# A change to a kernel

A Trainium2 kernel in raw Bass. Each change is traced through the code before it is run; then its result is given, and at the end why.

## The inputs

From the reference program:

~~~python
kernel_name = 'mk_seq_postln_d2_jaxref_r8_b3e881'
~~~

The reference program's inputs, by name, type and shape:

~~~text
L0_attn_x: float32 [16, 256, 128]
L0_attn_time_maa_x: float32 [1, 1, 128]
L0_attn_time_maa_w: float32 [1, 1, 128]
L0_attn_time_maa_k: float32 [1, 1, 128]
L0_attn_time_maa_v: float32 [1, 1, 128]
L0_attn_time_maa_r: float32 [1, 1, 128]
L0_attn_time_maa_g: float32 [1, 1, 128]
L0_attn_time_maa_w1: float32 [128, 160]
L0_attn_time_maa_w2: float32 [5, 32, 128]
L0_attn_time_decay: float32 [1, 1, 128]
L0_attn_time_decay_w1: float32 [128, 64]
L0_attn_time_decay_w2: float32 [64, 128]
L0_attn_W_r: float32 [128, 128]
L0_attn_W_k: float32 [128, 128]
L0_attn_W_v: float32 [128, 128]
L0_attn_W_g: float32 [128, 128]
L0_attn_W_o: float32 [128, 128]
L0_attn_ln_w: float32 [128]
L0_attn_ln_b: float32 [128]
L0_ffn_gate_w: float32 [8, 128]
L0_ffn_w1: float32 [8, 128, 512]
L0_ffn_b1: float32 [8, 512]
L0_ffn_w2: float32 [8, 512, 128]
L0_ffn_b2: float32 [8, 128]
L1_attn_Wq: float32 [128, 128]
L1_attn_Wk: float32 [128, 128]
L1_attn_Wv: float32 [128, 128]
L1_attn_cwq: float32 [128, 4]
L1_attn_cwk: float32 [128, 4]
L1_attn_cwv: float32 [128, 4]
L1_attn_Wb: float32 [128, 4]
L1_attn_Wid: float32 [128, 128]
L1_attn_alpha_id: float32 [4]
L1_attn_firs: float32 [4, 32, 3]
L1_attn_firl: float32 [4, 32, 63]
L1_attn_gW1: float32 [144, 128]
L1_attn_gb1: float32 [128]
L1_attn_gW2: float32 [128, 4]
L1_attn_gb2: float32 [4]
L1_attn_log_temp: float32 [4, 4]
L1_attn_floor_param: float32 [4, 4]
L1_attn_conv_res_logit: float32 [4]
L1_attn_o_norm_w: float32 [32]
L1_attn_Wo: float32 [128, 128]
L1_ffn_gate_w: float32 [128, 8]
L1_ffn_gate_b: float32 [8]
L1_ffn_w1: float32 [8, 128, 512]
L1_ffn_b1: float32 [8, 512]
L1_ffn_w2: float32 [8, 512, 128]
L1_ffn_b2: float32 [8, 128]
~~~

## The kernel

This version passes the check below. Parts that the changes do not touch are left out, as marked.

~~~python
# ... lines 1 to 3 stand in the diff
from concourse import mybir
F32 = mybir.dt.float32
U32 = mybir.dt.uint32
I32 = mybir.dt.int32
ALU = mybir.AluOpType
ACT = mybir.ActivationFunctionType
AX_X = mybir.AxisListType.X
P = 128
SEQ = 256
NSEQ = 16
TOK = NSEQ * SEQ
GT = 4
GTOK = GT * P
# ... lines 17 to 22 stand in the diff
    def restart(self, eng):
        eng.sem_clear(self.sem)
        self.n = 0
    def mark(self, ins):
        ins.then_inc(self.sem, 1)
        self.n += 1
        return self.n
def shape_constants():
    p = np.arange(P)
    c = {}
    c["ident"] = np.eye(P)
# ... lines 34 to 53 left out
def constant_columns():
    at, where = 0, {}
# ... lines 56 to 59 left out
def stream_rows(sp, x_rows, o_rows, xt, xo, s_x, s_xo, s_out):
    one = lambda rows, n: rows[bass.ds(n, 1)].rearrange("g p t c -> (g p) t c")
    def group(n, b, more, first=False):
# ... lines 63 to 66 left out
        sp.wait_ge(s_xo, n + 1)
        sp.dma_start(one(o_rows, n), xo[b][:]).then_inc(s_out, 16)
    sp.dma_start(xt[0][:], one(x_rows, 0)).then_inc(s_x[0], 16)
    group(0, 0, True, first=True)
# ... lines 71 to 76 left out
def lion_stage(nc, sem, x_in, x_out, w, consts):
    where, ncon = constant_columns()
    D_MIX, D_DECAY, NF = 32, 64, 5
# ... lines 80 to 82 left out
    with ctx:
        def sb(name, shape, dt=F32):
            return ctx.enter_context(nc.sbuf_tensor("a_" + name, shape, dt))
        def bank(name, shape=(P, GTOK)):
            return ctx.enter_context(nc.psum_tensor("a_" + name, list(shape), F32))
        con = sb("con", [P, ncon])
# ... lines 89 to 95 stand in the diff
        wT = sb("wT", [P, 5, P])
        lnwb = sb("lnwb", [P, 2])
        eps = sb("eps", [P, 2])
        xt = [sb(f"xt{i}", [P, GT, P]) for i in range(2)]
        xr = [sb(f"xr{i}", [P, GT, P]) for i in range(2)]
# ... lines 101 to 103 left out
        xin = sb("xin", [P, GTOK])
        hid1 = sb("hid1", [P, GTOK])
        hid2 = sb("hid2", [D_MIX, GTOK])
        xf = [sb(f"xf{i}", [P, GTOK]) for i in range(NF)]
# ... lines 108 to 110 left out
        E = sb("E", [P, 2, GTOK])
        ex = sb("ex", [P, 2, 2, GTOK])
        rk = [sb(f"rk{i}", [P, 4, GTOK]) for i in range(2)]
        kx = sb("kx", [P, 2, GTOK // 32, 4, 32])
        vx = [sb(f"vx{i}", [P, GTOK // 32, P]) for i in range(2)]
        vt = sb("vt", [P, GT, P])
# ... lines 117 to 127 stand in the diff
        z = sb("z", [P, GT, P])
        bst = sb("bst", [P, GT, 6])
        mv = sb("mv", [P, GT, 2])
        sdv = sb("sdv", [P, GT])
        rsv = sb("rsv", [P, GT])
        xo = [sb(f"xo{i}", [P, GT, P]) for i in range(2)]
        S4 = bank("scores", (P, 4, GTOK))
        Y = bank("y_bank")[:, :]
        X0, X1, X2 = [bank(f"free{i}")[:, :] for i in range(3)]
        s_w, s_zero = sem("lion_weights_in"), sem("lion_constants_set")
# ... lines 138 to 140 left out
        s_h, s_ht, s_mm = sem("lion_mix_hidden"), sem("lion_mix_tanh"), sem("lion_mix_factors")
        s_xf, s_hd, s_hdt = sem("lion_factor_inputs"), sem("lion_decay_hidden"), sem("lion_decay_tanh")
        s_wd, s_ew = sem("lion_decay_logits"), sem("lion_decay_exp")
        s_nf, s_ex = sem("lion_running_sums"), sem("lion_decay_factors")
        s_rk, s_g, s_gs = sem("lion_r_k_projected"), sem("lion_gate_projected"), sem("lion_gate_silu")
        s_v, s_vt = sem("lion_v_projected"), sem("lion_v_rows")
        s_vxp, s_vx = sem("lion_v_chunks_projected"), sem("lion_v_chunks")
        s_kd, s_ktp, s_kt = sem("lion_keys_scaled"), sem("lion_keys_transposed"), sem("lion_key_rows")
# ... lines 149 to 155 stand in the diff
        s_dve, s_act = sem("lion_vector_steps"), sem("lion_scalar_steps")
        block = ctx.enter_context(nc.Block())
        def steps(eng, step):
            step(0, 0, 0, True, False)
# ... lines 160 to 164 left out
        def _(sp):
            one = lambda rows, n: rows[bass.ds(n, 1)].rearrange("g p t c -> (g p) t c")
            sp.dma_start(xt[0][:], one(x_rows, 0)).then_inc(s_x[0], 16)
            loads = [(con[:], consts), (maa[:], w["maa"]), (maa_w1[:], w["maa_w1"]),
                     (dec_w1[:], w["dec_w1"]), (dec_w2[:], w["dec_w2"]), (decay[:], w["decay"]),
# ... lines 170 to 179 stand in the diff
            def step(n, b, first=False, more=True):
                if more:
                    sp.wait_ge(s_T, n + 1)
                    sp.dma_start(xt[b][:], one(x_rows, n + 2)).then_inc(s_x[b], 16)
                if not first:
                    sp.wait_ge(s_out, 16 * n)
                sp.wait_ge(s_xo, n + 1)
                sp.dma_start(one(o_rows, n), xo[b][:]).then_inc(s_out, 16)
                if more:
                    sp.dma_start(xr[b][:], one(x_rows, n + 2)).then_inc(s_xr[b], 16)
# ... lines 190 to 195 left out
            step(NG - 1, 1, more=False)
            sp.wait_ge(s_out, 16 * NG)
        NW = 16 * (8 + NF)
        @block.tensor
# ... lines 200 to 227 stand in the diff
                    pe.wait_ge(s_xf, NF * k + 5)
                    for t in range(GT):
                        i = mm(X1[:, t * P:(t + 1) * P], xf[2][:, t * P:(t + 1) * P], wT[:, 2, :],
                               start=True, stop=True)
                    i.then_inc(s_v, 1)
                    pe.wait_ge(s_hdt, k + 1)
                    mm(X0, dec_w2[:], hdec[:], start=True, stop=True).then_inc(s_wd, 1)
                elif slot in (5, 6):
                    pe.wait_ge(s_vt, k + 1)
                    for h in ((0, 1), (2, 3))[slot - 5]:
                        if h >= 2:
                            pe.wait_ge(s_vx, 4 * k + h - 1)
                        for c in range(4):
                            i = mm((X2, X1)[h % 2][:, c * P:(c + 1) * P], C["repeat"][:, c * P:(c + 1) * P],
                                   vt[:, h, :], start=True, stop=True)
                        i.then_inc(s_vxp, 1)
                    if slot == 5:
                        pe.wait_ge(s_ew, k + 1)
                        mm(X0, wT[:, 3, :], xf[4][:], start=True, stop=True).then_inc(s_g, 1)
                else:
                    pe.wait_ge(s_vx, 4 * k + 4)
                    mm(X1, wT[:, 1, :], xf[1][:], start=True, stop=True)
                    mm(X2, wT[:, 0, :], xf[3][:], start=True, stop=True).then_inc(s_rk, 1)
            def turn_keys(k, b):
                pe.wait_ge(s_gs, k + 1)
                pe.wait_ge(s_kd, k + 1)
                for t in range(GT):
                    i = nc.tensor.transpose(X0[:, t * P:(t + 1) * P],
                                            rk[b][:, 1 + 2 * (t % 2), t * P:(t + 1) * P], C["ident"])
                i.then_inc(s_ktp, 1)
            def states(k):
                pe.wait_ge(s_kt, k + 1)
                for t in range(GT):
                    i = mm(X1[:, t * P:(t + 1) * P], kt[:, t ^ 1, :], vt[:, t ^ 1, :], start=True, stop=True)
                i.then_inc(s_stp, 1)
# ... lines 263 to 290 stand in the diff
                for m in range(2 * GT):
                    t, h = m // 2, m % 2
                    if m % 4 == 0:
                        pe.wait_ge(s_kx, 4 * n + 2 * (m // 4) + 2)
                    if m:
                        pe.wait_ge(s_ata, 8 * n + m)
                    for q in (2 * h, 2 * h + 1):
                        o = (q % 2) * 160
                        for g in range(4):
                            rows = slice(32 * g, 32 * g + 32)
                            mm(S4[:, g, o + 32:o + 160], kx[rows, 0, 4 * t + q].rearrange("p h j -> p (h j)"),
                               rk[b][rows, 0, t * P:(t + 1) * P],
                               start=True, stop=True, skip_group_check=True)
                        for g in range(4):
                            rows = slice(32 * g, 32 * g + 32)
                            i = mm(S4[:, g, o:o + 32 * q + 32], kx[rows, 1, 4 * t + q].rearrange("p h j -> p (h j)"),
# ... lines 307 to 313 stand in the diff
                    if not last:
                        next_group(m, n + 1, 1 - b, r, first=first)
# ... lines 316 to 336 stand in the diff
            nc.gpsimd.memset(xp[:, :, 0:1], 0.0).then_inc(s_zero, 1)
            nc.gpsimd.memset(xp[:, :, SEQ + 1:SEQ + 2], 0.0).then_inc(s_zero, 1)
# ... lines 339 to 345 stand in the diff
                for h in range(4):
                    i = op(kx[:, 1, 8 * half:8 * half + 8, h, :],
                           rk[b][:, 3, half * 256:half * 256 + 256].rearrange("p (c j) -> p c j", j=32),
                           ACT.Copy, scale=C["heads4"][:, h:h + 1])
                i.then_inc(s_kx, 1)
            def next_group(slot, k, b):
                if slot == 0:
                    act.wait_ge(s_T, k + 1)
                    op(xp[:, :, 1:SEQ + 1], X0.rearrange("p (s t) -> p s t", s=GSEQ), ACT.Copy).then_inc(s_xp, 1)
# ... lines 355 to 361 stand in the diff
                elif slot == 4:
                    act.wait_ge(s_v, k + 1)
                    op(vt[:].rearrange("p t c -> p (t c)"), X1, ACT.Copy).then_inc(s_vt, 1)
                    act.wait_ge(s_wd, k + 1)
                    op(ew[:], X0, ACT.Exp, bias=decay[:, 0:1]).then_inc(s_ew, 1)
                elif slot == 5:
                    act.wait_ge(s_nf, k + 1)
                    op(ex[:, 0, :, :], E[:], ACT.Exp).then_inc(s_ex, 1)
# ... lines 370 to 384 stand in the diff
                    act.wait_ge(s_sc, 8 * n + m + 1)
                    op(at[m % 2][:].rearrange("p g q k -> p g (q k)"), S4[:, :, 0:320], ACT.Copy).then_inc(s_ata, 1)
                    if m == 1:
# ... lines 388 to 417 stand in the diff
            def then(ins):
                dve.wait_ge(s_dve, own.mark(ins))
            def spread(half, b):
                for h in range(4):
                    i = v.tensor_scalar(kx[:, 0, 8 * half:8 * half + 8, h, :],
                                        rk[b][:, 1, half * 256:half * 256 + 256].rearrange("p (c j) -> p c j", j=32),
                                        C["heads4"][:, h:h + 1], None, ALU.mult)
                i.then_inc(s_kx, 1)
            def factor(f, k):
                dve.wait_ge(s_mm, NF * k + f + 1)
                u = (nb, xin)[f % 2]
                then(v.scalar_tensor_tensor(u[:], (X0, X1, X2, X0, X1)[f], maa[:, 1 + f:2 + f], dx[:], ALU.add, ALU.mult))
                v.tensor_tensor(seqs(xf[f][:]), seqs(u[:]), x3, ALU.add).then_inc(s_xf, 1)
            def next_group(slot, k, b):
                if slot == 0:
                    dve.wait_ge(s_xp, k + 1)
                    then(v.tensor_tensor(seqs(nb[:]), xp[:, :, 0:SEQ], xp[:, :, 2:SEQ + 2], ALU.add))
                    then(v.scalar_tensor_tensor(seqs(dx[:]), seqs(nb[:]), 0.5, x3, ALU.mult, ALU.subtract))
                    v.scalar_tensor_tensor(seqs(xin[:]), seqs(dx[:]), maa[:, 0:1], x3, ALU.mult, ALU.add
                                           ).then_inc(s_xin, 1)
                elif slot == 2:
                    for f in range(3):
                        factor(f, k)
                elif slot == 3:
                    for f in (3, 4):
                        factor(f, k)
                elif slot == 4:
                    dve.wait_ge(s_ew, k + 1)
                    for s in range(GSEQ):
                        r = slice(s * SEQ, (s + 1) * SEQ)
                        i = own.mark(v.tensor_tensor_scan(E[:, 0, r], ones[:], ew[:, r], 0.0, ALU.mult, ALU.add))
                    dve.wait_ge(s_dve, i)
                    then(v.tensor_tensor(E[:, 1, :], E[:, 0, :], ew[:], ALU.subtract))
                    then(v.tensor_copy(mid[:].rearrange("p (d s) -> p d s", d=2),
                                       E[:].rearrange("p d (s t) -> p d s t", s=GSEQ)[:, :, :, SEQ // 2]))
# ... lines 453 to 463 stand in the diff
                                        C["vhead"].unsqueeze(1).broadcast_to([P, 4, P]), ALU.mult).then_inc(s_vx, 1)
# ... lines 465 to 474 stand in the diff
                                C["same8"].unsqueeze(1).broadcast_to([P, GT, P]), ALU.mult).then_inc(s_st, 1)
# ... lines 476 to 482 stand in the diff
                for t in range(GT):
                    i = v.bn_aggr(mv[:, t, :], bst[:, t, :])
                i.then_inc(s_z, 1)
            def norm(n, b, first=False):
                dve.wait_ge(s_lsd, n + 1)
                if not first:
                    dve.wait_ge(s_out, 16 * n)
                for t in range(GT):
                    i = v.tensor_scalar(xo[b][:, t, :], z[:, t, :], mv[:, t, 0:1], rsv[:, t:t + 1],
                                        ALU.subtract, ALU.mult)
                i.then_inc(s_xo, 1)
            def step(n, b, r, first, last):
                own.restart(dve)
                for m in range(2 * GT):
                    t, h = m // 2, m % 2
                    dve.wait_ge(s_ata, 8 * n + m + 1)
                    for q in (2 * h, 2 * h + 1):
# ... lines 500 to 522 stand in the diff
            spread(0, 0)
            state_mask(0, 0)
            steps(dve, step)
            own.restart(dve)
            sums(NG - 1, 1, NG // 2 - 1)
            norm(NG - 1, 1)
NE, FC = 8, 4
RT = TOK // P
# ... lines 531 to 533 left out
def moe_stage(nc, sem, tag, x_in, x_out, xs_rows, ys_rows, w, consts, topk, act_fn, gate_bias):
    where, ncon = constant_columns()
    NT = expert_tiles(topk)
    ctx = ExitStack()
    with ctx:
        def sb(name, shape, dt=F32):
            return ctx.enter_context(nc.sbuf_tensor(f"{tag}_{name}", shape, dt))
        k = {"C": {}, "sem": sem, "tag": tag, "NT": NT, "topk": topk}
# ... lines 542 to 549 left out
        k["slot"] = [sb(f"slot{i}", [P, RT], U32) for i in range(topk)]
        k["expert"] = sb("expert", [1, NT], I32)
        k["y"] = [sb(f"y{i}", [P, RT, P]) for i in range(topk)]
        k["s_w"] = sem(f"{tag}_weights_in")
# ... lines 554 to 556 left out
def moe_route(nc, k, x_in, xs_rows, w, consts, gate_bias):
    sem, tag, NT, topk, C, X, top, slot = (k[n] for n in ("sem", "tag", "NT", "topk", "C", "X", "top", "slot"))
    x_tiles = x_in.rearrange("(t p) c -> p t c", p=P)
    ctx = ExitStack()
    with ctx:
        def sb(name, shape, dt=F32):
            return ctx.enter_context(nc.sbuf_tensor(f"{tag}r_{name}", shape, dt))
# ... lines 564 to 585 left out
        s_w, s_c, s_set = k["s_w"], s("constants_in"), s("constants_set")
        s_x = [s(f"rows_in_{i}") for i in range(4)]
        s_zero, s_T, s_xT, s_lg, s_sh, s_pr = s("zeros_out"), s("transposed"), s("channel_major"), s("logits"), s("logits_shifted"), s("exps")
        s_pick, s_cnt, s_slot, s_sc, s_dve = s("picks"), s("counts"), s("slots"), s("scattered"), s("vector_steps")
# ... lines 590 to 592 left out
        def _(sp):
# ... lines 594 to 602 left out
            for rows in xs_rows:
                flat = rows.rearrange("(p j) c -> p (j c)", p=P)
                for q in range(4):
                    n = LT * P // 4
                    sp.dma_start(flat[:, q * n:(q + 1) * n], zero[:]).then_inc(s_zero, 16)
            for e in range(NE):
                sp.dma_start(k["w1"][:, e, 0:FC * P], w["w1"][:, e].rearrange("p f c -> p (f c)")).then_inc(s_w, 16)
                sp.dma_start(k["w2"][:, e], w["w2"][:, e]).then_inc(s_w, 16)
            sp.dma_start(k["w1"][:, :, FC * P:], w["b1"]).then_inc(s_w, 16)
            sp.dma_start(k["b2"][:].rearrange("p e c -> p (e c)"),
                         w["b2"].rearrange("e c -> (e c)").unsqueeze(0).broadcast_to([P, NE * P])).then_inc(s_w, 16)
        @block.gpsimd
        def _(pool):
# ... lines 616 to 620 left out
            pool.wait_ge(s_zero, 64 * topk)
# ... lines 622 to 627 left out
        def _(pe):
# ... lines 629 to 640 left out
                    i = nc.tensor.transpose(B[g % 2][:, t * P:(t + 1) * P], X[:, g * GT + t, :], C["ident"])
# ... lines 642 to 648 left out
            mm(B[0][:, 0:RT * NL], C["ones"], picks, start=True, stop=True).then_inc(s_cnt, 1)
        @block.scalar
        def _(act):
            op = nc.scalar.activation
            for g in range(NG):
# ... lines 654 to 656 left out
                op(xT[g % 2][:], B[g % 2], ACT.Copy).then_inc(s_xT, 1)
            act.wait_ge(s_sh, 1)
            op(pr[:], lg[:], ACT.Exp).then_inc(s_pr, 1)
        @block.vector
        def _(dve):
            v = nc.vector
            own = Steps(s_dve)
            def then(ins):
                dve.wait_ge(s_dve, own.mark(ins))
# ... lines 666 to 675 left out
            v.tensor_tensor(lg[:], lg[:], per_tile(mx[:]), ALU.subtract).then_inc(s_sh, 1)
# ... lines 677 to 682 left out
            dve.wait_ge(s_dve, i)
            for t in range(RT):
                i = own.mark(v.max_index(idx[:, t, :], top[:, t, :], pr[:, t, :]))
            dve.wait_ge(s_dve, i)
# ... lines 687 to 697 left out
            sums = run[1]
# ... lines 699 to 704 left out
            for i in range(topk):
                own_pairs = slice(i * NE, (i + 1) * NE)
                starts = base[1][:, i, 3:3 + NE]
                at = own.mark(v.scalar_tensor_tensor(place[:, :, own_pairs], starts.unsqueeze(1).broadcast_to([P, RT, NE]),
                                                     float(P), sums[:, 15:15 + RT, own_pairs], ALU.mult, ALU.add))
            dve.wait_ge(s_dve, at)
            then(v.tensor_tensor(place[:], place[:], by_pair(B[3][:, 0:RT * NL]), ALU.add))
            for i in range(topk):
# ... lines 713 to 715 left out
                v.tensor_copy(slot[i][:], pf[i][:]).then_inc(s_slot, 1)
# ... lines 717 to 722 left out
def moe_experts(nc, k, xs_rows, ys_rows, act_fn):
    sem, tag, NT, C, w1, w2, b2, expert = (k[n] for n in ("sem", "tag", "NT", "C", "w1", "w2", "b2", "expert"))
    NI, NI1 = NT // 8, LT // 8
    topk, X, slot, y = (k[n] for n in ("topk", "X", "slot", "y"))
# ... lines 727 to 729 left out
    with ctx:
        def sb(name, shape, dt=F32):
            return ctx.enter_context(nc.sbuf_tensor(f"{tag}e_{name}", shape, dt))
# ... lines 733 to 742 left out
        s_T, s_xT, s_cur, s_up, s_h, s_dn, s_y = s("tile_transposed"), s("tile_channel_major"), s("tile_weights"), s("up"), s("hidden"), s("down"), s("results")
        s_sc, s_y0 = s("second_choices_scattered"), s("first_results_in")
        s_w = k["s_w"]
# ... lines 746 to 770 left out
        def _(sp):
            one = lambda rows, g, b: rows[bass.ds(g, 1), b].rearrange("g p t c -> (g p) t c")
            def body(g, last, i):
                for b in range(2):
                    done = g * 8 + 4 * b + 4
                    if not last:
# ... lines 777 to 780 left out
                        rows = one(xs_tiles[i + 1], 0, b) if ends else one(xs_tiles[i], g + 1 - i * NI1, b)
                        sp.dma_start(xs[b][:], rows).then_inc(s_in[b], 16)
                    sp.wait_ge(s_y, done)
# ... lines 784 to 790 left out
        def _(pe):
            mm = nc.tensor.matmul
            def turn(g, u):
                if u % 4 == 0:
                    pe.wait_ge(s_in[u // 4], g * 16 + 16)
                nc.tensor.transpose(BT[u % 2][:, 0:P], xs[u // 4][:, u % 4, :], C["ident"]).then_inc(s_T, 1)
            def down(j, u, e):
                pe.wait_ge(s_h, j + 1)
# ... lines 799 to 803 left out
            pe.wait_ge(s_w, NW)
# ... lines 805 to 826 left out
        def _(act):
            op = nc.scalar.activation
            def body(g, last, i):
                for u in range(8):
# ... lines 831 to 833 left out
                    for f in range(FC):
                        i = op(h[u % 2][:, f, :], BU[u % 2][:, f * P:(f + 1) * P], act_fn,
                               bias=cur[u % 2][:, FC * P + f:FC * P + f + 1])
                    i.then_inc(s_h, 1)
            rounds(act, body)
        @block.vector
        def _(dve):
# ... lines 841 to 849 left out
            def result(j, u, g):
# ... lines 851 to 854 left out
                v.tensor_tensor(ys[u // 4][:, u % 4, :], BY[u % 2][:, 0:P],
                                b2[:, bass.ds(e, 1), :].rearrange("p e c -> p (e c)"), ALU.add).then_inc(s_y, 1)
            dve.wait_ge(s_w, NW)
# ... lines 858 to 871 left out
def moe_combine(nc, k, ys_rows, x_out):
    sem, tag, topk, X, top, slot = (k[n] for n in ("sem", "tag", "topk", "X", "top", "slot"))
    o_tiles = x_out.rearrange("(g t p) c -> g p t c", t=GT, p=P)
    ctx = ExitStack()
    with ctx:
        def sb(name, shape, dt=F32):
            return ctx.enter_context(nc.sbuf_tensor(f"{tag}c_{name}", shape, dt))
        eps = sb("eps", [P, 1])
        y = k["y"]
        bst = sb("bst", [P, RT, 6])
        mv = sb("mv", [P, RT, 2])
        sdv = sb("sdv", [P, RT])
        rsv = sb("rsv", [P, RT])
        def s(name):
            return sem(f"{tag}_{name}")
        s_set, s_y = s("eps_set"), [s(f"results_in_{g}") for g in range(NG)]
        s_z, s_sd, s_o, s_out, s_dve = s("sum_stats"), s("sum_deviation"), s("rows_ready"), s("rows_out"), s("combine_steps")
        block = ctx.enter_context(nc.Block())
        @block.gpsimd
        def _(pool):
            nc.gpsimd.memset(eps[:], LN_EPS).then_inc(s_set, 1)
            for g in range(NG):
                for t in range(g * GT, g * GT + GT):
                    nc.gpsimd.indirect_dma_start(y[topk - 1][:, t, :], None, ys_rows[topk - 1],
                                                 bass.IndirectOffsetOnAxis(ap=slot[topk - 1][:, t:t + 1], axis=0)
                                                 ).then_inc(s_y[g], 16)
        @block.vector
        def _(dve):
            v = nc.vector
            own = Steps(s_dve)
            def finish(g):
                dve.wait_ge(s_sd, g + 1)
                r = slice(g * GT, g * GT + GT)
                dve.wait_ge(s_dve, own.mark(v.reciprocal(rsv[:, r], sdv[:, r])))
# ... lines 906 to 908 left out
            for g in range(NG):
                tiles = range(g * GT, g * GT + GT)
                dve.wait_ge(s_y[g], 16 * GT)
                for i in range(topk):
                    for t in tiles:
                        at = own.mark(v.scalar_tensor_tensor(X[:, t, :], y[i][:, t, :], top[:, t, i:i + 1], X[:, t, :],
                                                             ALU.mult, ALU.add))
                    dve.wait_ge(s_dve, at)
                for t in tiles:
                    at = own.mark(v.bn_stats(bst[:, t, :], X[:, t, :]))
                dve.wait_ge(s_dve, at)
                for t in tiles:
                    i = v.bn_aggr(mv[:, t, :], bst[:, t, :])
                i.then_inc(s_z, 1)
# ... lines 923 to 926 left out
        def _(act):
            act.wait_ge(s_set, 1)
            for g in range(NG):
                r = slice(g * GT, g * GT + GT)
                act.wait_ge(s_z, g + 1)
                nc.scalar.activation(sdv[:, r], mv[:, r, 1], ACT.Sqrt, bias=eps[:, 0:1]).then_inc(s_sd, 1)
# ... lines 933 to 939 left out
def delta_project(nc, sem, keep, x_in, v_rows, s_rows, w, consts):
# ... lines 941 to 945 left out
    with ctx:
        def sb(name, shape, dt=F32):
            return ctx.enter_context(nc.sbuf_tensor("c_" + name, shape, dt))
        con = sb("con", [P, ncon])
        C = {k: con[:, a:b] for k, (a, b) in where.items()}
# ... lines 951 to 954 left out
        eps = sb("eps", [P, 1])
# ... lines 956 to 962 left out
        sq = [sb(f"sq{i}", [P, GTOK]) for i in range(2)]
        sd = [sb(f"sd{i}", [P, GTOK]) for i in range(2)]
# ... lines 965 to 975 left out
        s_w, s_set, s_x, s_out = s("weights_in"), s("constants_set"), [s("rows_in_0"), s("rows_in_1")], s("rows_out")
        s_T, s_xT, s_p, s_pad, s_beta = s("transposed"), s("channel_major"), s("projected"), s("padded"), s("beta")
        s_cv, s_act, s_sq, s_ss, s_sd = s("convolved"), s("silu"), s("squared"), s("square_sums"), s("norms")
        s_n, s_kq, s_hs, s_keep = s("normalized"), s("score_operands"), s("head_rows"), s("kept")
        s_sc, s_m, s_fir, s_tp, s_rows = s("scores"), s("scores_masked"), s("short_fir"), s("value_rows"), s("value_rows_copied")
        s_ln, s_dve = s("logarithms"), s("vector_steps")
# ... lines 982 to 990 left out
        def _(sp):
            for b in range(2):
                sp.dma_start(xt[b][:], one(x_tiles, b)).then_inc(s_x[b], 16)
            for dst, src in [(con[:], consts), (wqkv[:], w["wqkv"]), (wb[:], w["wb"]), (taps[:], w["taps"]),
                             (fir[:], w["firs"])]:
                sp.dma_start(dst, src).then_inc(s_w, 16)
# ... lines 997 to 1010 left out
        def _(pe):
            mm = nc.tensor.matmul
            pe.wait_ge(s_w, 80)
# ... lines 1014 to 1016 left out
                    i = nc.tensor.transpose(B[0][:, t * P:(t + 1) * P], xt[b][:, t, :], C["ident"])
# ... lines 1018 to 1024 left out
            def step(n, b, r, first, last):
                if not first:
                    pe.wait_ge(s_m, 2 * n)
                for k in range(2):
                    pe.wait_ge(s_sq, 2 * n + k + 1)
# ... lines 1030 to 1034 left out
                    i = nc.tensor.transpose(B[7][:, t * P:(t + 1) * P], vs[:, t // 2, o:o + P], C["ident"])
# ... lines 1036 to 1040 left out
                for c in range(GTOK // 32):
                    for h in range(4):
                        rows = slice(32 * h, 32 * h + 32)
# ... lines 1044 to 1051 left out
                    i = nc.tensor.transpose(B[7][:, t * P:(t + 1) * P], fa[0][:, t * P:(t + 1) * P], C["ident"])
# ... lines 1053 to 1117 left out
        def _(dve):
            v = nc.vector
            own = Steps(s_dve)
# ... lines 1121 to 1124 left out
            def then(ins):
                dve.wait_ge(s_dve, own.mark(ins))
# ... lines 1127 to 1134 left out
            def step(n, b, r, first, last):
# ... lines 1136 to 1140 left out
                for j in range(1, 4):
                    for k in range(3):
                        dve.wait_ge(s_dve, tap[k])
                        ins = v.scalar_tensor_tensor(seqs(cv[k][j % 2][:]), pad[k][:, :, j:SEQ + j], taps[:, k, j:j + 1],
# ... lines 1145 to 1175 left out
def delta_invert(nc, sem, keep, long_fir, v_rows, w, consts):
    where, ncon = constant_columns()
    NT, GC = TOK // P, 16
# ... lines 1179 to 1182 left out
    with ctx:
        def sb(name, shape, dt=F32):
            return ctx.enter_context(nc.sbuf_tensor("i_" + name, shape, dt))
        con = sb("con", [P, ncon])
        C = {k: con[:, a:b] for k, (a, b) in where.items()}
# ... lines 1188 to 1197 left out
        s_w, s_v, s_toe = s("constants_in"), s("values_in"), [s("toeplitz_in_0"), s("toeplitz_in_1")]
        s_fir, s_fc, s_ft, s_long = s("fir"), s("fir_copied"), s("fir_transposed"), s("fir_rows")
        s_at, s_M, s_done, s_ut, s_U, s_dve = s("chunks_transposed"), s("chunk_rows"), s("inverted"), s("back_transposed"), s("kept"), s("vector_steps")
# ... lines 1201 to 1212 left out
        def _(pe):
# ... lines 1214 to 1220 left out
                i = nc.tensor.transpose(Q[k % 4][:, (c % 4) * P:(c % 4 + 1) * P], A[:, :, c], C["ident"])
# ... lines 1222 to 1238 left out
            for r in range(P // GC):
# ... lines 1240 to 1242 left out
                for j in range(GC):
                    ch, rows, at = r * GC + j, 32 * (j % 4), (j // 4) * P
# ... lines 1245 to 1263 left out
        def _(act):
# ... lines 1265 to 1271 left out
            def rows(r):
# ... lines 1273 to 1290 left out
        def _(dve):
# ... lines 1292 to 1294 left out
            own = Steps(s_dve)
            for j in range(1, 31):
                rows = 31 - j
# ... lines 1298 to 1318 left out
        def sb(name, shape, dt=F32):
            return ctx.enter_context(nc.sbuf_tensor("r_" + name, shape, dt))
# ... lines 1321 to 1329 left out
        s_in, s_set, s_w, s_wn, s_u, s_ua = [s("chunks_in_0"), s("chunks_in_1")], s("state_zero"), s("w"), s("w_copied"), s("u"), s("u_copied")
# ... lines 1331 to 1399 left out
def gate_stage(nc, sem, oT, long_fir, v_rows, s_rows, x_in, x_out, w, consts):
# ... lines 1401 to 1408 left out
    with ctx:
        def sb(name, shape, dt=F32):
            return ctx.enter_context(nc.sbuf_tensor("g_" + name, shape, dt))
        con = sb("con", [P, ncon])
        C = {k: con[:, a:b] for k, (a, b) in where.items()}
# ... lines 1414 to 1427 left out
        eps = sb("eps", [P, 1])
        xt = [sb(f"xt{i}", [P, GT, P]) for i in range(2)]
        xo = [sb(f"xo{i}", [P, GT, P]) for i in range(2)]
        X = [sb(f"X{i}", [P, NA, TH, 32]) for i in range(2)]
# ... lines 1432 to 1446 left out
        mv = sb("mv", [P, GT, 2])
        sdv = sb("sdv", [P, GT])
        rsv = sb("rsv", [P, GT])
# ... lines 1450 to 1452 left out
        s_w, s_set, s_x, s_out, s_xo = s("weights_in"), s("constants_set"), [s("rows_in_0"), s("rows_in_1")], s("rows_out"), s("rows_ready")
# ... lines 1454 to 1456 left out
        s_xc, s_sq, s_ms, s_l2, s_st = s("centered"), s("squared"), s("mean_squares"), s("norms"), s("stats")
        s_stp, s_sT, s_h, s_hid, s_lg = s("stats_transposed"), s("stats_copied"), s("hidden"), s("gelu"), s("logits")
        s_sh, s_ex, s_id, s_o, s_o2 = s("logits_shifted"), s("exps"), s("identity_branch"), s("mixed"), s("mixed_squared")
        s_rms, s_rsd, s_on, s_ot, s_oc = s("mixed_mean_square"), s("mixed_deviation"), s("normed"), s("normed_transposed"), s("normed_copied")
        s_pj, s_z, s_sd, s_dve = s("projected"), s("sum_stats"), s("sum_deviation"), s("vector_steps")
# ... lines 1462 to 1535 left out
                    i = nc.tensor.transpose(B[0][:, tiles[t]], xt[b][:, t, :], C["ident"])
# ... lines 1537 to 1543 left out
                                            od[b][:].rearrange("p s n c -> p (s n c)")[:, tiles[t]], C["ident"])
# ... lines 1545 to 1553 left out
                    i = nc.tensor.transpose(B[0][:, tiles[t]], stats[:, t, :], C["ident"])
# ... lines 1555 to 1580 left out
                    mm(B[2][:, tiles[t]], xT[b][:, tiles[t]], C["ident"], start=(t == 0), stop=False,
                       skip_group_check=True)
# ... lines 1583 to 1623 left out
            def sum_deviation(n):
                act.wait_ge(s_z, n + 1)
                op(sdv[:], mv[:, :, 1], ACT.Sqrt, bias=eps[:, 0:1]).then_inc(s_sd, 1)
# ... lines 1627 to 1663 left out
            def then(ins):
                dve.wait_ge(s_dve, own.mark(ins))
# ... lines 1666 to 1767 left out
        def sb(name, shape):
            return ctx.enter_context(nc.sbuf_tensor("keep_" + name, shape, F32))
# ... lines 1770 to 1828 left out
        def sem(name):
            sems.append(nc.alloc_semaphore(name=name))
            return sems[-1]
# ... lines 1832 to 1839 left out
def kernel(**inputs):
# ... lines 1841 to 1848 left out
    for name, a in laid.items():
        a = np.ascontiguousarray(a)
        arrays["in_" + name] = a
        ins[name] = nc.dram_tensor("in_" + name, a.shape, mybir.dt.from_np(a.dtype), kind="ExternalInput").ap()
# ... lines 1853 to 1860 left out
~~~

## The check

Each version is built for the chip and then run in the instruction-level simulator with its race detector on. The run must end, and the outputs must be finite and agree with the reference within bounds. A version can fail by a data race, a semaphore race, a deadlock, NaN or inf, wrong values, a read of memory that it has not written, or a refusal by the build. The simulator fills memory that was never written with NaN and refuses most reads of bytes that still belong to an earlier tile.

## Change 1, to the kernel above

~~~diff
--- before.py
+++ after.py
@@ -1,3 +1,4 @@
+import math
 from contextlib import ExitStack
 import numpy as np
 import concourse.bass as bass
@@ -17,6 +18,7 @@
 GSEQ = GTOK // SEQ
 NG = TOK // GTOK
 LN_EPS = 1e-5
+CAP, FLOOR = math.exp(60.0), math.exp(-60.0)
 class Steps:
     def __init__(self, sem):
         self.sem, self.n = sem, 0
@@ -89,7 +91,7 @@
         C = {k: con[:, a:b] for k, (a, b) in where.items()}
         maa = sb("maa", [P, 6])
         maa_w1 = sb("maa_w1", [P, NF * D_MIX])
-        maa_w2 = sb("maa_w2", [P, NF, P])
+        maa_w2 = sb("maa_w2", [P, 2, P])
         dec_w1 = sb("dec_w1", [P, D_DECAY])
         dec_w2 = sb("dec_w2", [D_DECAY, P])
         decay = sb("decay", [P, 1])
@@ -117,11 +119,12 @@
         kt = sb("kt", [P, GT, P])
         st = [sb(f"st{i}", [P, GT, P]) for i in range(2)]
         at = [sb(f"at{i}", [P, 4, 2, 160]) for i in range(2)]
-        y = sb("y", [P, GTOK])
         sq = sb("sq", [P, GTOK])
         sd = sb("sd", [P, GTOK])
         rs = sb("rs", [P, GTOK])
         gs = [sb(f"gs{i}", [P, GTOK]) for i in range(2)]
+        th = sb("th", [P, GTOK])
+        wv = sb("wv", [P, P])
         mid = sb("mid", [P, 2 * GSEQ])
         ya = sb("ya", [P, GTOK])
         yn = sb("yn", [P, GTOK])
@@ -149,7 +152,9 @@
         s_kx = sem("lion_keys_spread")
         s_stp, s_st = sem("lion_states"), sem("lion_states_masked")
         s_sc, s_ata, s_atd = sem("lion_scores"), sem("lion_scores_copied"), sem("lion_diagonals_masked")
-        s_y, s_ys, s_cen, s_sq = sem("lion_y"), sem("lion_y_copied"), sem("lion_y_centered"), sem("lion_y_squared")
+        s_y, s_sq = sem("lion_y"), sem("lion_y_squared")
+        s_wvp, s_wv, s_ln = sem("lion_wv_product"), sem("lion_wv_copied"), sem("lion_norm_weights_halved")
+        s_th = sem("lion_gate_tanh")
         s_var, s_sd, s_yn = sem("lion_y_variance"), sem("lion_y_deviation"), sem("lion_y_gated")
         s_o, s_z, s_lsd, s_xo = sem("lion_projected"), sem("lion_sum_stats"), sem("lion_sum_deviation"), sem("lion_rows_ready")
         s_out, s_lln = sem("lion_rows_out"), sem("lion_sum_logarithm")
@@ -170,10 +175,9 @@
                      (wT[:], w["wT"]), (lnwb[:], w["lnwb"])]
             for dst, src in loads:
                 sp.dma_start(dst, src).then_inc(s_w, 16)
-            sp.wait_ge(s_zero, 1)
             for f in range(NF):
                 r = D_MIX * (f % 4)
-                sp.dma_start(maa_w2[r:r + D_MIX, f, :], w["maa_w2"][f]).then_inc(s_w, 16)
+                sp.dma_start(maa_w2[r:r + D_MIX, f // 4, :], w["maa_w2"][f]).then_inc(s_w, 16)
             sp.dma_start(xt[1][:], one(x_rows, 1)).then_inc(s_x[1], 16)
             for b in range(2):
                 sp.dma_start(xr[b][:], one(x_rows, b)).then_inc(s_xr[b], 16)
@@ -200,28 +204,29 @@
         def _(pe):
             mm = nc.tensor.matmul
             pe.wait_ge(s_w, NW)
-            pe.wait_ge(s_zero, 4)
+            pe.wait_ge(s_zero, 5)
             def next_group(slot, k, b, r, first=False):
                 if slot == 0:
                     pe.wait_ge(s_x[b], 16 * r + 16)
-                    if not first:
-                        pe.wait_ge(s_sd, k - 1)
                     for t in range(GT):
                         i = nc.tensor.transpose(X0[:, t * P:(t + 1) * P], xt[b][:, t, :], C["ident"])
                     i.then_inc(s_T, 1)
                 elif slot == 1:
                     pe.wait_ge(s_xin, k + 1)
                     mm(X1, maa_w1[:, 0:P], xin[:], start=True, stop=True)
-                    mm(X2[0:D_MIX, :], maa_w1[:, P:P + D_MIX], xin[:], start=True, stop=True).then_inc(s_h, 1)
+                    mm(X0[0:D_MIX, :], maa_w1[:, P:P + D_MIX], xin[:], start=True, stop=True).then_inc(s_h, 1)
                 elif slot == 2:
                     pe.wait_ge(s_ht, k + 1)
+                    if not first:
+                        pe.wait_ge(s_z, k - 1)
                     for f, bank_f in enumerate((X0, X1, X2)):
-                        mm(bank_f, maa_w2[:, f, :], hid1[:], start=True, stop=True).then_inc(s_mm, 1)
+                        rows = slice(D_MIX * f, D_MIX * f + D_MIX)
+                        mm(bank_f, maa_w2[rows, 0, :], hid1[rows, :], start=True, stop=True).then_inc(s_mm, 1)
                 elif slot == 3:
                     pe.wait_ge(s_xf, NF * k + 1)
-                    mm(X0, maa_w2[:, 3, :], hid1[:], start=True, stop=True).then_inc(s_mm, 1)
+                    mm(X0, maa_w2[3 * D_MIX:P, 0, :], hid1[3 * D_MIX:P, :], start=True, stop=True).then_inc(s_mm, 1)
                     pe.wait_ge(s_xf, NF * k + 2)
-                    mm(X1, maa_w2[0:D_MIX, 4, :], hid2[:], start=True, stop=True).then_inc(s_mm, 1)
+                    mm(X1, maa_w2[0:D_MIX, 1, :], hid2[:], start=True, stop=True).then_inc(s_mm, 1)
                     pe.wait_ge(s_xf, NF * k + 3)
                     mm(X2[0:D_DECAY, :], dec_w1[:], xf[0][:], start=True, stop=True).then_inc(s_hd, 1)
                 elif slot == 4:
@@ -263,28 +268,27 @@
             def project_out(n):
                 pe.wait_ge(s_yn, n + 1)
                 for t in range(GT):
-                    i = mm(Y[:, t * P:(t + 1) * P], yn[:, t * P:(t + 1) * P], wT[:, 4, :], start=True, stop=True)
+                    i = mm(X2[:, t * P:(t + 1) * P], yn[:, t * P:(t + 1) * P], wT[:, 4, :], start=True, stop=True)
                 i.then_inc(s_o, 1)
             def step(n, b, r, first, last):
                 def attend(m):
                     t, h = m // 2, m % 2
                     if m == 0:
                         pe.wait_ge(s_st, n + 1)
-                        if not first:
-                            pe.wait_ge(s_z, n)
                     pe.wait_ge(s_atd, 8 * n + m + 1)
                     if h == 0:
                         d = 2 * (1 - t % 2)
                         mm(Y[:, t * P:(t + 1) * P], st[b][:, t, :], rk[b][:, d, t * P:(t + 1) * P],
                            start=(t == 0), stop=False, skip_group_check=True)
-                    for g in range(4):
-                        for q in (2 * h, 2 * h + 1):
-                            k = 32 * q + 32
-                            val = vx[b][:, 4 * t + q, 32 * g:32 * g + 32]
-                            mm(Y[32 * g:32 * g + 32, t * P:t * P + k], val, at[m % 2][:, g, q % 2, 0:k],
+                    for q in (2 * h, 2 * h + 1):
+                        k = 32 * q + 32
+                        for g in range(4):
+                            mm(Y[32 * g:32 * g + 32, t * P:t * P + k], vx[b][:, 4 * t + q, 32 * g:32 * g + 32],
+                               at[m % 2][:, g, q % 2, 0:k],
                                start=False, stop=False, skip_group_check=True)
-                            i = mm(Y[32 * g:32 * g + 32, t * P + k - 32:(t + 1) * P], val,
-                                   at[m % 2][:, g, q % 2, k:160],
+                        for g in range(4):
+                            i = mm(Y[32 * g:32 * g + 32, t * P + k - 32:(t + 1) * P],
+                                   vx[b][:, 4 * t + q, 32 * g:32 * g + 32], at[m % 2][:, g, q % 2, k:160],
                                    start=False, stop=(q == 3), skip_group_check=True)
                     if m == 7:
                         i.then_inc(s_y, 1)
@@ -307,7 +311,7 @@
                                    rk[b][rows, 2, t * P:t * P + 32 * q + 32],
                                    start=True, stop=True, skip_group_check=True)
                     i.then_inc(s_sc, 1)
-                    if m == 0 and not first:
+                    if m == 1 and not first:
                         project_out(n - 1)
                     if m:
                         attend(m - 1)
@@ -316,21 +320,24 @@
                 attend(2 * GT - 1)
                 if not last:
                     turn_keys(n + 1, 1 - b)
-                pe.wait_ge(s_ys, n + 1)
-                mm(X2, C["center8"], y[:], start=True, stop=True).then_inc(s_cen, 1)
+                pe.wait_ge(s_sq, n + 1)
+                mm(X2, C["mean8"], sq[:], start=True, stop=True).then_inc(s_var, 1)
                 if not last:
                     states(n + 1)
-                pe.wait_ge(s_sq, n + 1)
-                mm(X0, C["mean8"], sq[:], start=True, stop=True).then_inc(s_var, 1)
+            nc.tensor.transpose(Y[:, 0:P], wT[:, 2, :], C["ident"]).then_inc(s_wvp, 1)
             for slot in range(8):
                 next_group(slot, 0, 0, 0, first=True)
+                if slot == 1:
+                    pe.wait_ge(s_wv, 1)
+                    mm(Y[:, P:2 * P], wv[:], C["center8"], start=True, stop=True).then_inc(s_wvp, 1)
+                elif slot == 3:
+                    pe.wait_ge(s_wv, 2)
             turn_keys(0, 0)
             states(0)
             steps(pe, step)
             project_out(NG - 1)
         @block.gpsimd
         def _(pool):
-            nc.gpsimd.memset(maa_w2[:], 0.0).then_inc(s_zero, 1)
             nc.gpsimd.memset(eps[:, 0:1], 64e-5).then_inc(s_zero, 1)
             nc.gpsimd.memset(eps[:, 1:2], LN_EPS).then_inc(s_zero, 1)
             nc.gpsimd.memset(ones[:], 1.0).then_inc(s_zero, 1)
@@ -339,7 +346,7 @@
         @block.scalar
         def _(act):
             act.wait_ge(s_w, NW)
-            act.wait_ge(s_zero, 6)
+            act.wait_ge(s_zero, 5)
             op = nc.scalar.activation
             own = Steps(s_act)
             def spread(half, b):
@@ -355,7 +362,7 @@
                 elif slot == 1:
                     act.wait_ge(s_h, k + 1)
                     op(hid1[:], X1, ACT.Tanh)
-                    op(hid2[:], X2[0:D_MIX, :], ACT.Tanh).then_inc(s_ht, 1)
+                    op(hid2[:], X0[0:D_MIX, :], ACT.Tanh).then_inc(s_ht, 1)
                 elif slot == 3:
                     act.wait_ge(s_hd, k + 1)
                     op(hdec[:], X2[0:D_DECAY, :], ACT.Tanh).then_inc(s_hdt, 1)
@@ -370,15 +377,22 @@
                     op(ex[:, 1, :, :], E[:], ACT.Exp, scale=-1.0).then_inc(s_ex, 1)
                 elif slot == 6:
                     act.wait_ge(s_g, k + 1)
-                    op(gs[b][:], X0, ACT.Silu).then_inc(s_gs, 1)
+                    op(th[:], X0, ACT.Tanh, scale=0.5).then_inc(s_th, 1)
             def key_rows(k):
                 act.wait_ge(s_ktp, k + 1)
                 op(kt[:].rearrange("p t c -> p (t c)"), X0, ACT.Copy).then_inc(s_kt, 1)
-            def sum_deviation(n):
-                act.wait_ge(s_z, n + 1)
-                op(sdv[:], mv[:, :, 1], ACT.Ln, bias=eps[:, 1:2]).then_inc(s_lln, 1)
-                act.wait_ge(s_lln, n + 1)
-                op(rsv[:], sdv[:], ACT.Exp, scale=-0.5).then_inc(s_lsd, 1)
+            def deviations(y_of, z_of, b):
+                if y_of is not None:
+                    act.wait_ge(s_var, y_of + 1)
+                    i = own.mark(op(sd[:], X2, ACT.Ln, bias=eps[:, 0:1]))
+                if z_of is not None:
+                    act.wait_ge(s_z, z_of + 1)
+                    i = own.mark(op(sdv[:], mv[:, :, 1], ACT.Ln, bias=eps[:, 1:2]))
+                act.wait_ge(s_act, i)
+                if y_of is not None:
+                    op(rs[:], sd[:], ACT.Exp, scale=-0.5).then_inc(s_sd, 1)
+                if z_of is not None:
+                    op(rsv[:], sdv[:], ACT.Exp, scale=-0.5).then_inc(s_lsd, 1)
             def step(n, b, r, first, last):
                 own.restart(act)
                 for m in range(2 * GT):
@@ -388,30 +402,30 @@
                         spread(1, b)
                     if not last:
                         next_group(m, n + 1, 1 - b)
-                    if m == 1 and not first:
-                        sum_deviation(n - 1)
+                act.wait_ge(s_y, n + 1)
+                op(sq[:], Y, ACT.Square).then_inc(s_sq, 1)
                 if not last:
                     key_rows(n + 1)
-                act.wait_ge(s_y, n + 1)
-                op(y[:], Y, ACT.Copy).then_inc(s_ys, 1)
-                act.wait_ge(s_cen, n + 1)
-                op(sq[:], X2, ACT.Square).then_inc(s_sq, 1)
-                if not last:
                     spread(0, 1 - b)
-                act.wait_ge(s_var, n + 1)
-                act.wait_ge(s_act, own.mark(op(sd[:], X0, ACT.Ln, bias=eps[:, 0:1])))
-                op(rs[:], sd[:], ACT.Exp, scale=-0.5).then_inc(s_sd, 1)
+                deviations(n, None if first else n - 1, b)
             for slot in range(8):
                 next_group(slot, 0, 0)
+                if slot == 0:
+                    act.wait_ge(s_wvp, 1)
+                    op(wv[:], Y[:, 0:P], ACT.Copy).then_inc(s_wv, 1)
+                elif slot == 1:
+                    act.wait_ge(s_wvp, 2)
+                    op(wT[:, 2, :], Y[:, P:2 * P], ACT.Copy).then_inc(s_wv, 1)
             key_rows(0)
             spread(0, 0)
             steps(act, step)
-            sum_deviation(NG - 1)
+            own.restart(act)
+            deviations(None, NG - 1, 1)
         @block.vector
         def _(dve):
             v = nc.vector
             dve.wait_ge(s_w, NW)
-            dve.wait_ge(s_zero, 6)
+            dve.wait_ge(s_zero, 5)
             own = Steps(s_dve)
             x3 = xp[:, :, 1:SEQ + 1]
             seqs = lambda a: a.rearrange("p (s t) -> p s t", s=GSEQ)
@@ -453,11 +467,13 @@
                     for d in range(2):
                         for s in range(GSEQ):
                             r = slice(s * SEQ, (s + 1) * SEQ)
-                            i = own.mark(v.tensor_scalar(E[:, d, r], E[:, d, r], mid[:, 2 * d + s:2 * d + s + 1],
-                                                         -60.0, ALU.subtract, ALU.max))
-                    dve.wait_ge(s_dve, i)
-                    v.tensor_scalar(E[:], E[:], 60.0, None, ALU.min).then_inc(s_nf, 1)
+                            i = v.tensor_scalar(E[:, d, r], E[:, d, r], mid[:, 2 * d + s:2 * d + s + 1],
+                                                -60.0, ALU.subtract, ALU.max)
+                    i.then_inc(s_nf, 1)
                 elif slot in (5, 6):
+                    if slot == 6:
+                        dve.wait_ge(s_th, k + 1)
+                        v.scalar_tensor_tensor(gs[b][:], th[:], 1.0, X0, ALU.add, ALU.mult).then_inc(s_gs, 1)
                     for h in ((0, 1), (2, 3))[slot - 5]:
                         dve.wait_ge(s_vxp, 4 * k + h + 1)
                         v.tensor_tensor(vx[b][:, 4 * h:4 * h + 4, :], (X2, X1)[h % 2].rearrange("p (c k) -> p c k", c=4),
@@ -465,10 +481,12 @@
                 elif slot == 7:
                     dve.wait_ge(s_ex, 2 * k + 2)
                     dve.wait_ge(s_rk, k + 1)
-                    then(v.tensor_tensor(rk[b][:, 1, :], X1, ex[:, 0, 0, :], ALU.mult))
-                    v.tensor_tensor(rk[b][:, 3, :], X1, ex[:, 1, 1, :], ALU.mult)
-                    v.tensor_tensor(rk[b][:, 0, :], X2, ex[:, 1, 0, :], ALU.mult)
-                    v.tensor_tensor(rk[b][:, 2, :], X2, ex[:, 0, 1, :], ALU.mult).then_inc(s_kd, 1)
+                    capped = lambda o, e, x: v.scalar_tensor_tensor(o, e, CAP, x, ALU.min, ALU.mult)
+                    floored = lambda o, e, x: v.scalar_tensor_tensor(o, e, FLOOR, x, ALU.max, ALU.mult)
+                    then(capped(rk[b][:, 1, :], ex[:, 0, 0, :], X1))
+                    floored(rk[b][:, 3, :], ex[:, 1, 1, :], X1)
+                    floored(rk[b][:, 0, :], ex[:, 1, 0, :], X2)
+                    capped(rk[b][:, 2, :], ex[:, 0, 1, :], X2).then_inc(s_kd, 1)
             def state_mask(k, b):
                 dve.wait_ge(s_stp, k + 1)
                 v.tensor_tensor(st[b][:], X1.rearrange("p (t c) -> p t c", t=GT),
@@ -476,7 +494,7 @@
             def sums(n, b, r):
                 dve.wait_ge(s_xr[b], 16 * r + 16)
                 dve.wait_ge(s_o, n + 1)
-                then(v.tensor_tensor(z[:], Y.rearrange("p (t c) -> p t c", t=GT), xr[b][:], ALU.add))
+                then(v.tensor_tensor(z[:], X2.rearrange("p (t c) -> p t c", t=GT), xr[b][:], ALU.add))
                 for t in range(GT):
                     i = own.mark(v.bn_stats(bst[:, t, :], z[:, t, :]))
                 dve.wait_ge(s_dve, i)
@@ -500,23 +518,24 @@
                         d = at[m % 2][:, :, q % 2, 32 * q:32 * q + 64]
                         i = v.tensor_tensor(d, d, C["diag"].unsqueeze(1).broadcast_to([P, 4, 64]), ALU.mult)
                     i.then_inc(s_atd, 1)
-                    if m == 0 and not first:
-                        sums(n - 1, 1 - b, r - 1)
                     if m == 1:
                         spread(1, b)
+                        if not first:
+                            sums(n - 1, 1 - b, r - 1)
                     if not last:
                         next_group(m, n + 1, 1 - b)
-                    if m == 1 and not first:
-                        norm(n - 1, 1 - b, first=isinstance(n, int) and n == 1)
                 if not last:
                     dve.wait_ge(s_kd, n + 2)
                     spread(0, 1 - b)
                     state_mask(n + 1, 1 - b)
                 dve.wait_ge(s_sd, n + 1)
-                then(v.tensor_tensor(ya[:], X2, rs[:], ALU.mult))
+                then(v.tensor_tensor(ya[:], Y, rs[:], ALU.mult))
                 then(v.tensor_scalar(ya[:], ya[:], lnwb[:, 0:1], lnwb[:, 1:2], ALU.mult, ALU.add))
                 v.tensor_tensor(yn[:], ya[:], gs[b][:], ALU.mult).then_inc(s_yn, 1)
+                if not first:
+                    norm(n - 1, 1 - b, first=isinstance(n, int) and n == 1)
             own.restart(dve)
+            v.tensor_scalar(lnwb[:], lnwb[:], 0.5, None, ALU.mult)
             for slot in range(8):
                 next_group(slot, 0, 0)
             dve.wait_ge(s_kd, 1)
~~~

### Trace

1. Hunks in order.
 - `CAP`, `FLOOR` added.
 - `maa_w2` shrinks from [P,5,P] to [P,2,P]; buffer `y` goes, `th` and `wv` come.
 - Semaphores `s_ys`, `s_cen` go; `s_wvp`, `s_wv`, `s_ln`, `s_th` come.
 - SP drops `wait_ge(s_zero, 1)` and loads `maa_w2` into slots `f // 4`.
 - PE: slot 0 loses the `s_sd` wait, slot 1 uses X0 instead of X2, slot 2 waits `s_z`, and the mix matmuls use K=32 rows.
 - `project_out` writes X2 instead of Y and moves to m==1; `attend` loses its `s_z` wait and reorders g; the variance goes to X2; `wv` products go through Y in the prologue.
 - Pool drops one memset, and all waits become 5.
 - ACT: Tanh replaces Silu, `deviations` replaces `sum_deviation`, Square reads Y.
 - DVE: the upper clamp moves after the exp, gate `gs` is built on DVE, `sums` reads X2, `norm` goes to the end of the step, `lnwb` is halved.

2. Counts. Memsets on `s_zero` were maa_w2, two eps, ones and two xp, 6 in all; now 5. PE, ACT and DVE wait for 5. DMAs on `s_w`: 8 loads + 5, so `NW = 16 * (8 + NF)` still fits. SBUF per partition: maa_w2 −1536 B, y −2048, th +2048, wv +512, so it shrinks.

3. Is any part of `maa_w2` read unwritten? f=0..3 fill rows 32f of slot 0, f=4 fills rows 0:32 of slot 1. Reads are `maa_w2[rows, 0, :]`, `[3 * D_MIX:P, 0, :]` and `[0:D_MIX, 1, :]`. Each lies in a loaded part. lhsT and rhs both start at 32f (at 0 for f=4), so they agree on the row tile. The Trainium skill's PSUM page warns that two row tiles writing one bank can collide: f=0,1,2 write X0, X1, X2; f=3 into X0 follows `s_xf` NF*k+1 and f=4 into X1 follows NF*k+2. No bank is shared in flight.

4. X0. Slot 0 of group n+1 follows `turn_keys(n)` data, read by `key_rows`; `states(n)` had PE wait `s_kt` n+1 earlier. The variance no longer lives there, so the missing `s_sd` wait protects nothing. Slot 1 overwrites X0 after `s_xin`, which DVE raises after `s_xp`, after ACT's read. Slot 2 waits `s_ht`, raised after ACT read X0 for `hid2`. In slot 6 both ACT (Tanh) and DVE (`gs`) read X0; DVE waits `s_th`, and `turn_keys` waits `s_gs`. Ordered.

5. X2 at step n. Slot 7's product is read by DVE before `s_kd`; `turn_keys(n+1)` waits that before the variance matmul. ACT reads the variance, raises `s_sd`; DVE raises `s_yn`; `project_out` waits `s_yn` and writes X2. DVE `sums` reads it and raises `s_z`. Slot 2, k=n+1, waits `s_z >= k-1 = n`: at n=1 this is 1, from `sums(0)`. In step 0 `first` skips it, and no projection exists. Last step: there are no slots; does the variance write follow `sums(6)`? `attend(7)` waits `s_atd` 64, issued by DVE after `sums` at m=1. That closes it.

6. Y. Does `attend(0)` of step n overwrite Y of n-1 too early? Readers are ACT Square and DVE `ya`. PE at m=1 runs `project_out(n - 1)`, which waits `s_yn` n, before `attend(m - 1)`. Both reads are done. In step 0 the earlier user is the prologue: PE waits `s_wv` 2 after slot 3. `start=(t == 0)` clears the bits of the whole bank, so the prologue's bits do no harm; the reorder over g only changes the order in which the matmuls are issued, since all regions of t follow the state matmul.

7. Prologue handshake: transpose gives `s_wvp` 1; ACT after slot 0 copies, `s_wv` 1; PE after slot 1 multiplies, `s_wvp` 2; ACT after slot 1 writes `wT[:, 2, :]`, `s_wv` 2. Slot 1 of ACT needs `s_h`, raised before PE's wait. No cycle. The PE transpose read of wT[:,2] precedes ACT's overwrite through `s_wvp`. The first use in slot 4 follows the wait for 2. Value: wv.T @ center8 = wT2 @ center8, values centred per head. States and attention are linear in v, with one weight per head, so Y arrives centred and Square needs no separate centring, provided center8 is block-diagonal and symmetric; its definition is left out.

8. Gate. (tanh(x/2)+1)·x = 2·silu(x); `lnwb` halves both scale and bias. Exact. The halving carries no increment and `s_ln` is never used. Is the later read of `lnwb` stale? The Trainium skill's VectorE page warns that an unwaited same-engine read after write can be stale. Here slot 0's `then(...)` marks later DVE instructions and waits for them; DVE is a strict FIFO, and dozens of waited operations lie between the halving and the `lnwb` read. Safe.

9. Clamps. min(exp(E),CAP) equals exp(min(E,60)); max(exp(-E),FLOOR) equals exp(-min(E,60)). ex[0,·] is capped, ex[1,·] floored, matching the four products. Each instruction has one PSUM input. Could exp(E) be inf on the way? E after the middle is a sum of up to 127 values of `ew`; reaching 88 needs a mean near 0.7. The decay inputs are left out; even then min brings it to CAP. It stays a residual risk.

10. Does the last `tensor_scalar` increment cover the four? FIFO order, like the `i.then_inc(s_atd, 1)` style; E's next write by DVE follows `s_ex` 2k+2.

11. `deviations`. Step 0: one mark, wait 1. Step n: two marks, wait 2, then exps. All marks are complete before the next `restart` clears. `s_z` n comes from m=1 of the same step. `s_lsd` after step 7 is 7; the final call makes 8, and `norm(7)` waits 8. `rsv`: ACT's write follows `s_z` n, which DVE issued after `norm(n-2)`. `mv` and `z` are rewritten only in the next step, after `norm` waited `s_lsd`.

12. Deadlock at a step's end: PE attend(7), turn_keys, then wait `s_sq`; ACT waits `s_y`, squares, key_rows, spread, waits `s_var`; PE variance, then `states` waits `s_kt`, already issued; DVE state_mask, then `s_sd`, then `norm`. No cycle. At m=1 DVE waits `s_o` n; PE needs only `s_yn` n from the former step. SP: step(n) loads xt for n+2 after `s_xo` n, raised at the end of step n; it is needed at step n+1. Progress holds, also for n=0 and 1.

13. Other rewrites. `th` is rewritten after PE waited `s_gs`; `gs[b]` was last read by DVE's own `yn` product, which PE waited for over `s_yn` and DVE learns over `s_o` before the rewrite; ACT's `spread(0)` follows `key_rows`, hence `s_ktp` and `s_kd`; `sq` is rewritten after the next `s_y`.

14. Weighing: no fault was met. The riskiest new access is `project_out` into X2 beside the mix factors, closed by `pe.wait_ge(s_z, k - 1)`. The remaining doubts are an overflow in the uncapped exp and the constants left out. The forecast is that the version passes.

Verdict before the run: it passes the check (chance of passing: 82 in 100).

### Result

The version produced NaN or inf.

~~~text
NonfiniteError: dt.float32@a_E_set:[[1024, 128], [1, 1024]]_acted has 1899 nonfinite elements, 1.448822021484375%
~~~

## Trying a fix

The message names the result of an activation that reads all of `E`: 1024 elements on each of 128 partitions, 1899 of 131072 nonfinite. Slot 5 runs two such activations. The one with `scale=-1.0` stays at or below exp(60), since `E` keeps its lower bound of -60. The plain `op(ex[:, 0, :, :], E[:], ACT.Exp)` leaves fp32 once `E` exceeds about 88.7. Change 1 removed `v.tensor_scalar(E[:], E[:], 60.0, None, ALU.min)`, so the running sums reach it with no upper bound. `CAP` acts only in slot 7, after the check has seen inf; step 9 wrongly lets that later minimum excuse it. The bound must precede the exponential. The existing `tensor_scalar` already spends both operations on subtract and max, so the minimum returns as its own instruction, behind a wait.

~~~diff
--- before.py
+++ after.py
@@ -468,7 +468,8 @@
                         for s in range(GSEQ):
                             r = slice(s * SEQ, (s + 1) * SEQ)
-                            i = v.tensor_scalar(E[:, d, r], E[:, d, r], mid[:, 2 * d + s:2 * d + s + 1],
-                                                -60.0, ALU.subtract, ALU.max)
-                    i.then_inc(s_nf, 1)
+                            i = own.mark(v.tensor_scalar(E[:, d, r], E[:, d, r], mid[:, 2 * d + s:2 * d + s + 1],
+                                                         -60.0, ALU.subtract, ALU.max))
+                    dve.wait_ge(s_dve, i)
+                    v.tensor_scalar(E[:], E[:], 60.0, None, ALU.min).then_inc(s_nf, 1)
                 elif slot in (5, 6):
                     if slot == 6:
~~~

Both exponentials now see values from -60 to 60 and stay finite. The four marks enter the same `own` count and are waited for before the minimum, which alone raises `s_nf`, so its count per group stays one. `CAP` and `FLOOR` remain as harmless bounds. No space is added. What remains is a fault that the early stop hid, in the moved X2, Y or gate work or in the left-out `center8`; the trace's ordering holds there. Chance of passing: 87 in 100.

The patched version failed with a data race.

~~~text
RaceCondition: Single-core race (core 0)
WRITE(a_z) without proper synchronization with prior op READ(a_z) which is DVE instruction #525, but this WRITE is only synchronized with DVE instructions through #524.
Prior Instruction I-2419 : DVE TensorScalarPtr wait:S[lion_rows_out]>=R[DVE_tmp_2416] out=[dt.float32@a_xo1_set:[[512, 128], [1, 128]]] in=[dt.float32@a_z_set:[[512, 128], [1, 128]], dt.float32@a_mv_set:[[8, 128], [1, 1]], dt.float32@a_rsv_set:[[4, 128], [1, 1]]] op0=AluOpType.subtract reverse0=False op1=AluOpType.mult reverse1=False apply_transpose=False is_tensor_scalar_addr=False is_scalar_tensor_tensor=False is_tensor_tensor_scan=False negate_second_output=False 
[cut]
~~~

### A second try, on top of the first

The run shows the first fault gone: no nonfinite value, but a race that it hid. DVE #525 is the first `tensor_scalar` of `norm`, reading `z` into `xo1`. The write of `z` in the next `sums` is ordered only through #524, likely the `yn` product, which reaches DVE again over `s_yn` and `s_o`. Change 1 moved `norm` behind that product. In ordinary steps the `then` calls of `next_group(0, ...)` come between. The last step has no `next_group`, and its `spread` waits for nothing, so `sums(NG - 2, ...)` may overwrite `z` too early. `xo1` fits `norm(NG - 3, 1)` before it. The closing `sums(NG - 1, ...)` after `norm(NG - 2, ...)` has the same gap. Waiting on `s_xo` at the end of `norm` closes both.

~~~diff
--- before.py
+++ after.py
@@ -511,4 +511,5 @@
                                         ALU.subtract, ALU.mult)
                 i.then_inc(s_xo, 1)
+                dve.wait_ge(s_xo, n + 1)
             def step(n, b, r, first, last):
                 own.restart(dve)
~~~

`norm(n)` raises `s_xo` to n + 1 with its fourth instruction, so the new wait covers all four reads of `z` before any later `sums`. It depends only on DVE's own earlier work, so it adds no cycle, and SP already waits for the same count without consuming it. No count or space changes. The run already reached the last step without another report; what is left unseen is its end, the later stages and the values. Chance of passing: 88 in 100.

The patched version passed the check.

The run confirms both hunks together; it was not run on a chip. The first try looked for a hidden fault only in the X2, Y and gate work and in `center8`; the one that came lay in the moved `norm` and its reads of `z`. The minimum bounds `E` before either exponential, and the wait orders every `norm` before the next write of `z`. The patch gives up one part of the change, the dropped minimum, so `CAP` and `FLOOR` now bound nothing further. The wait also stands in steps where `next_group` already gave the order. No run tested the gap before the closing `sums(NG - 1, ...)` alone. The call of the last step is left out, so its place is inferred.

## Why change 1 failed

The rule is from the printed message: an activation whose result is NaN or inf fails the run, whatever a later instruction makes of it. Before the change the minimum at 60 stood before `s_nf`, and ACT waits for `s_nf` before its exponentials.

The second fault has its own rule: an instruction that overwrites a buffer must be ordered after the end of the last read, and under the race detector queue order between two DVE compute instructions is not enough. Here a wait on a count that a later or the same DVE instruction raised supplies that order. Before the change `norm` ran at m == 1, and the `then` calls on `ya` at the end of each step stood between its reads and the next `sums`. With `norm` behind them, no such wait was left before the `sums` of the last step and before the closing `sums`.

By the code, on a chip min(inf, CAP) would be CAP and the floored side would become FLOOR, so the products would be those of the clamped form. That is likely, not run.

The trace in hindsight. Step 9 went wrong. It asked "Could exp(E) be inf on the way?", found the right threshold ("a mean near 0.7" over 127 values), and then set it aside with "even then min brings it to CAP", leaving only a residual risk. That answers whether the product is right, while the check also judges what ACT writes in slot 5. A clamp at 60 in the earlier code was a hint that large sums were expected, though not proof that 88.7 is passed.

Step 11 missed the second fault. It let `z` be rewritten "only in the next step, after `norm` waited `s_lsd`". That wait comes before the reads of `norm` and says nothing of their end. Following DVE from `norm` to the next `sums` in the last step would have shown no wait on a later DVE count.

Step 14 listed the overflow as a leftover doubt and named `project_out` into X2 as the riskiest access; the patched version passes with that access as it was. The equality of capped and clamped forms in step 9 is correct as arithmetic.

To carry over. When a change moves a clamp from before an exp to after it, bound the exp's input without the clamp and compare it with about 88.7 in fp32; a later min can mend the result but not an intermediate that the check refuses. When it moves a read later, look for a wait between that read's end and the next write, in the last step too.
